# Token stage: double-buffered PSUM for the weighted sums and token scores, with the ones column of x supplied from DRAM

A Trainium2 kernel in raw Bass, reviewed for correctness before it was run.

## The reference

~~~python
import numpy as np
import jax
import jax.numpy as jnp
def _softmax(x, axis=-1):
    return jax.nn.softmax(x, axis=axis)
def _gelu(x):
    return jax.nn.gelu(x, approximate=True)
def _silu(x):
    return jax.nn.silu(x)
def _sigmoid(x):
    return jax.nn.sigmoid(x)
def _layernorm(x, axis=-1, eps=1e-05):
    m = jnp.mean(x, axis=axis, keepdims=True)
    v = jnp.var(x, axis=axis, keepdims=True)
    return (x - m) / jnp.sqrt(v + eps)
def _scatter_add(tgt, idx, src, axis=0):
    return tgt.at[idx].add(src)
def _segment_sum(src, seg, n):
    return jax.ops.segment_sum(src, seg, n)
kernel_name = 'mk_xattn_seq_d1_seqx_r2_543892'
def setup_inputs(seed: int=0):
    np.random.seed(seed)
    _w = jnp.asarray
    def _rec_inputs():
        import jax
        import jax.numpy as jnp
        _rk = jax.random.key(seed)
        x = -0.0001548 + 1 * jax.random.normal(jax.random.fold_in(_rk, 1), (2, 1024, 640), jnp.float32)
        _lenS = 1024 - jax.random.randint(jax.random.fold_in(_rk, 7), (2,), 0, max(1, 1024 // 4) + 1, jnp.int32)
        _lenS2 = 2048 - jax.random.randint(jax.random.fold_in(_rk, 8), (2,), 0, max(1, 2048 // 4) + 1, jnp.int32)
        _ctx_768P = jax.random.normal(jax.random.fold_in(_rk, 11), (2, 16, 384), jnp.float32)
        _ctx_768c = jax.random.dirichlet(jax.random.fold_in(_rk, 511), 0.3 * jnp.ones((16,), jnp.float32), (2, 2048))
        _ctx_768t = jnp.einsum('bsk,bkd->bsd', _ctx_768c, _ctx_768P)
        _ctx_768t = _ctx_768t * jax.lax.rsqrt(jnp.mean(jnp.square(_ctx_768t)) + 1e-12) * 0.953939
        ctx_768 = 0.00141353 + 0.998943 * (_ctx_768t + 0.3 * jax.random.normal(jax.random.fold_in(_rk, 611), (2, 2048, 384), jnp.float32))
        return (x, ctx_768)
    x, ctx_768 = _rec_inputs()
    def _L0_xattn_setup():
        import jax, jax.numpy as jnp
        import numpy as np
        HEADS = 8
        NUM_TOKENS = 4
        CROSS_ATTENTION_DIM = 384
        def _mha(q, k, v, heads=HEADS):
            B, Sq, H = q.shape
            Sk = k.shape[1]
            d = H // heads
            qh = q.reshape(B, Sq, heads, d).transpose(0, 2, 1, 3)
            kh = k.reshape(B, Sk, heads, d).transpose(0, 2, 1, 3)
            vh = v.reshape(B, Sk, heads, d).transpose(0, 2, 1, 3)
            scores = jnp.einsum('bhqd,bhkd->bhqk', qh, kh) * jnp.asarray(d, q.dtype) ** (-0.5)
            probs = jax.nn.softmax(scores, axis=-1)
            out = jnp.einsum('bhqk,bhkd->bhqd', probs, vh)
            return out.transpose(0, 2, 1, 3).reshape(B, Sq, H)
        key = jax.random.key(seed)
        ks = jax.random.split(key, 10)
        B, S, H, CAD, T = (4, 512, 640, CROSS_ATTENTION_DIM, NUM_TOKENS)
        sc = 0.02
        return {'hidden_states': jax.random.normal(ks[0], (B, S, H), jnp.float32), 'encoder_hidden_states': jax.random.normal(ks[1], (B, 77 + T, CAD), jnp.float32), 'Wq': jax.random.normal(ks[2], (H, H), jnp.float32) * sc, 'Wk': jax.random.normal(ks[3], (CAD, H), jnp.float32) * sc, 'Wv': jax.random.normal(ks[4], (CAD, H), jnp.float32) * sc, 'Wq_ca': jax.random.normal(ks[5], (T, H), jnp.float32) * sc, 'Wk_ca': jax.random.normal(ks[6], (CAD, H), jnp.float32) * sc, 'Wv_ca': jax.random.normal(ks[7], (CAD, H), jnp.float32) * sc, 'Wout': jax.random.normal(ks[8], (H, H), jnp.float32) * sc, 'b_out': jnp.zeros((H,), jnp.float32)}
    _L0_xattn_all = _L0_xattn_setup()
    _L0_xattn_in = {k: v for k, v in _L0_xattn_all.items() if k in ('Wq', 'Wk', 'Wv', 'Wq_ca', 'Wk_ca', 'Wv_ca', 'Wout', 'b_out')}
    del _L0_xattn_all
    return {'x': x, 'ctx_768': ctx_768, 'L0_xattn_Wq': _L0_xattn_in['Wq'], 'L0_xattn_Wk': _L0_xattn_in['Wk'], 'L0_xattn_Wv': _L0_xattn_in['Wv'], 'L0_xattn_Wq_ca': _L0_xattn_in['Wq_ca'], 'L0_xattn_Wk_ca': _L0_xattn_in['Wk_ca'], 'L0_xattn_Wv_ca': _L0_xattn_in['Wv_ca'], 'L0_xattn_Wout': _L0_xattn_in['Wout'], 'L0_xattn_b_out': _L0_xattn_in['b_out']}
def reference(x, ctx_768, L0_xattn_Wq, L0_xattn_Wk, L0_xattn_Wv, L0_xattn_Wq_ca, L0_xattn_Wk_ca, L0_xattn_Wv_ca, L0_xattn_Wout, L0_xattn_b_out):
    import jax
    import jax.numpy as jnp
    def _L0_xattn_ref(hidden_states, encoder_hidden_states, Wq, Wk, Wv, Wq_ca, Wk_ca, Wv_ca, Wout, b_out):
        import jax, jax.numpy as jnp
        import numpy as np
        HEADS = 8
        NUM_TOKENS = 4
        CROSS_ATTENTION_DIM = 384
        def _mha(q, k, v, heads=HEADS):
            B, Sq, H = q.shape
            Sk = k.shape[1]
            d = H // heads
            qh = q.reshape(B, Sq, heads, d).transpose(0, 2, 1, 3)
            kh = k.reshape(B, Sk, heads, d).transpose(0, 2, 1, 3)
            vh = v.reshape(B, Sk, heads, d).transpose(0, 2, 1, 3)
            scores = jnp.einsum('bhqd,bhkd->bhqk', qh, kh) * jnp.asarray(d, q.dtype) ** (-0.5)
            probs = jax.nn.softmax(scores, axis=-1)
            out = jnp.einsum('bhqk,bhkd->bhqd', probs, vh)
            return out.transpose(0, 2, 1, 3).reshape(B, Sq, H)
        residual = hidden_states
        unet_size = residual.shape[1]
        end_pos = encoder_hidden_states.shape[1] - NUM_TOKENS
        enc = encoder_hidden_states[:, :end_pos, :]
        ca = encoder_hidden_states[:, end_pos:, :]
        query = hidden_states @ Wq
        keyt = enc @ Wk
        valt = enc @ Wv
        hs = _mha(query, keyt, valt)
        ca_q1 = jnp.einsum('btc,th->bch', ca, Wq_ca)
        indices = np.linspace(0, CROSS_ATTENTION_DIM - 1, unet_size).astype(np.int64)
        ca_q1 = ca_q1[:, indices, :]
        ca_hs1 = _mha(ca_q1, residual, residual)
        ca_q2 = ca_hs1 @ Wq
        ca_k2 = ca @ Wk_ca
        ca_v2 = ca @ Wv_ca
        ca_hs2 = _mha(ca_q2, ca_k2, ca_v2)
        out = hs + ca_hs2
        out = out @ Wout + b_out
        out = out + residual
        return out
    x = _L0_xattn_ref(x, ctx_768, L0_xattn_Wq, L0_xattn_Wk, L0_xattn_Wv, L0_xattn_Wq_ca, L0_xattn_Wk_ca, L0_xattn_Wv_ca, L0_xattn_Wout, L0_xattn_b_out)
    return x
_drawn_inputs = setup_inputs
def setup_inputs(seed=0):
    import zlib
    import numpy as np
    out = dict(_drawn_inputs(seed))
    spreads = {'L0_xattn_b_out': (0.0, 0.1)}
    factors = {'L0_xattn_Wq': 8.0, 'L0_xattn_Wk': 8.0, 'L0_xattn_Wq_ca': 8.0, 'L0_xattn_Wk_ca': 8.0}
    for name, (base, spread) in spreads.items():
        noise = np.random.default_rng([zlib.crc32(name.encode()), seed]).standard_normal(out[name].shape)
        drawn = base * np.exp(spread * noise) if base else spread * noise
        out[name] = jnp.asarray(drawn.astype(out[name].dtype))
    for name, factor in factors.items():
        out[name] = (out[name] * factor).astype(out[name].dtype)
    return out
~~~

## The kernel before

This version passed the check below.

Parts that the change does not touch are left out, as marked.

~~~python
from contextlib import ExitStack
import concourse.bass as bass
from concourse import mybir
import numpy as np
F32 = mybir.dt.float32
F32R = mybir.dt.float32r
ALU = mybir.AluOpType
ACT = mybir.ActivationFunctionType
AX = mybir.AxisListType.X
P = 128
B, SQ, HID = 2, 1024, 640
SKV, CD, NT = 2048, 384, 4
SK = SKV - NT
NH = 8
D = HID // NH
SCALE = float(D) ** -0.5
MC, KC = HID // P, CD // P
HT = NH * NT
K3 = 3 * HT
CH = 512
HALF = HID // 2
KT = SKV // P
LASTK = SK - (KT - 1) * P
ST = SQ // P
G = B * NH
DA = D + 1
LO_A = P - D
LO_B = D - LO_A
SHIFT = D + LO_B
VW_AT = (5, 6)
MAX_FROM = 7
PB = 4
PF = 4
MXN = ST * SKV // CH
PIECES = (2, 3, 2, 3, 3, 2, 3, 3, 2, 3, 3, 3)
POOL_T = (4,)
SPLIT_AT = 1
# ... lines 38 to 41 left out
class Scope:
    def __init__(self, nc, stack):
        self.nc, self.stack = nc, stack
    def sb(self, name, shape, dt=F32):
        return self.stack.enter_context(self.nc.sbuf_tensor(name, shape, dt))
    def psum(self, name, shape, dt=F32):
        return self.stack.enter_context(self.nc.psum_tensor(name, shape, dt))
    def sem(self, name):
        return self.stack.enter_context(self.nc.semaphore(name))
class Heads:
# ... lines 52 to 89 left out
    def fill_ones(self, pool, p):
        pool.memset(self.kb[p][3 * 32:SHIFT + 1, :].bitcast(F32), 1.0).then_inc(self.kb_ones, 1)
        pool.wait_ge(self.kb_ones, p + 1)
        pool.memset(self.v_s[p][0][:, :, D:DA].bitcast(F32), 1.0).then_inc(self.v_ones, 1)
        pool.memset(self.v_s[p][1][:, :, D:DA].bitcast(F32), 0.0).then_inc(self.v_ones, 1)
    def load_a(self, sp, scratch, i, p):
        r = lambda off, n: bass.ds((2 * i + p) * D + off, n)
# ... lines 97 to 118 left out
    def split_v(self, pool, scratch, i, p):
# ... lines 120 to 125 left out
        pool.tensor_tensor(hi[:, :, 0:D], src, self.one[:, :, None].to_broadcast([P, KT, D]),
                           ALU.mult).then_inc(self.vh_done, 1)
        pool.wait_ge(self.vh_done, g + 1)
        pool.tensor_tensor(lo[:, :, 0:D], src, hi[:, :, 0:D].bitcast(F32),
# ... lines 130 to 148 left out
    def top(self, dve, i, p):
# ... lines 150 to 152 left out
        dve.wait_ge(self.mtop_done, g + 1)
        dve.tensor_scalar(self.mneg[:, p, :], self.mtop[:, p, :], -1.0, None, ALU.mult).then_inc(self.neg_done, 1)
        dve.wait_ge(self.neg_done, g + 1)
    def invert(self, dve, p, count):
        dve.wait_ge(self.den_in[p], count * 16)
        dve.reciprocal(self.rden[p][:], self.den[p][:]).then_inc(self.rden_done[p], 1)
    def spread(self, eng, scratch, i, p):
        g = 2 * i + p
# ... lines 161 to 164 left out
        eng.dma_start(scratch["rden"][bass.ds(g, 1), :].rearrange("o (p j) -> p (o j)", p=P),
                      self.rden[p][:]).then_inc(self.rden_out, 16)
        eng.wait_ge(self.rden_out, (g + 1) * 16)
        eng.wait_ge(self.norm_done, g + 1)
# ... lines 169 to 178 left out
def project(nc, kept, w, d, scratch):
    NS = SKV // CH
    NQ = SQ // CH
    RING = 3
    with ExitStack() as stack:
# ... lines 184 to 221 left out
        NJ = len(jobs)
# ... lines 223 to 230 left out
        NSP, NR = len(split_jobs), len(ring_jobs)
# ... lines 232 to 234 left out
        with nc.Block() as block:
# ... lines 236 to 286 left out
            def _(act):
                for i in range(RING):
                    act.sem_inc(ring_out[i], 32)
                def split_ctx(b, c):
                    act.wait_ge(ctx_in[c % 2], (b * (NS // 2) + c // 2 + 1) * 16)
                    act.wait_ge(full, b * NJ + read_ctx(c - 2))
                    act.activation(ctx_s[c % 2][0][:], ctx_f[c % 2][:, 0], ACT.Copy).then_inc(ctx_hi, 1)
                def split_x(b, q):
                    act.wait_ge(x_in, (b * NQ + q + 1) * 16)
                    act.wait_ge(full, b * NJ + read_x(q - 1))
                    act.activation(x_s[0][:], x_f[:, 0], ACT.Copy).then_inc(x_hi, 1)
                def split_ca(b):
                    act.wait_ge(ca_in, (b + 1) * 16)
                    act.wait_ge(full, b * NJ + NJ)
                    act.activation(ca[0:K3, :], ca_f[0:K3, 0:NH * CD], ACT.Copy).then_inc(ca_hi, 1)
                for n, (name, stage) in enumerate(stages):
                    act.wait_ge(w_in[n], 16)
                    act.activation(w[name][0][:], stage, ACT.Copy).then_inc(w_hi, 1)
                with act.Fori(0, B) as b:
                    nr = 0
                    split_ctx(b, 0)
                    split_x(b, 0)
                    for n, (kind, c, m) in enumerate(jobs):
# ... lines 310 to 318 left out
                        if kind == "u":
                            dst = u_all[0:K3, bass.ds(b * SQ + c * CH, CH)]
                            act.activation(dst, banks[n % 8][0:K3, :], ACT.Copy).then_inc(hi_done, 1)
                        else:
                            act.wait_ge(ring_out[nr % RING], (b * (NR // RING) + nr // RING + 1) * 32)
                            act.activation(ring[nr % RING][0][:], banks[n % 8][:], ACT.Copy).then_inc(hi_done, 1)
                            nr += 1
            @block.vector
            def _(dve):
# ... lines 328 to 337 left out
                def split_ca(b):
                    dve.wait_ge(ca_hi, b + 1)
                    rows = slice(HT, 2 * HT)
                    dve.tensor_tensor(ca[rows, :], ca_f[rows, 0:NH * CD], ca[rows, :].bitcast(F32),
                                      ALU.subtract).then_inc(ca_lo, 1)
                for n, (name, stage) in enumerate(stages):
# ... lines 344 to 347 left out
                with dve.Fori(0, B) as b:
# ... lines 349 to 351 left out
                    for n, (kind, c, m) in enumerate(jobs):
# ... lines 353 to 373 left out
                        if kind == "u":
                            dst = u_all[2 * HT:K3, bass.ds(b * SQ + c * CH, CH)]
                            dve.tensor_tensor(dst, bank[2 * HT:K3, :], dst.bitcast(F32),
                                              ALU.subtract).then_inc(done, 1)
                        else:
# ... lines 379 to 384 left out
                    dve.wait_ge(top_done, b * 2 + 1)
                    dve.tensor_scalar(kept["ntop"][:, bass.ds(b, 1), :], top[:, None, :], -1.0, None,
                                      ALU.mult).then_inc(top_done, 1)
                    dve.wait_ge(top_done, b * 2 + 2)
            @block.tensor
            def _(pe):
# ... lines 391 to 393 left out
                with pe.Fori(0, B) as b:
                    for n, (kind, c, m) in enumerate(jobs):
# ... lines 396 to 401 left out
                        if kind == "m":
                            hc, u = m
                            if (hc, u) == (0, 0):
                                pe.wait_ge(ca_lo, b + 2)
                                pe.wait_ge(done, b * NJ + last["u", NQ - 1] + 1 + 8)
                            at = hc // KC * CD + hc % KC
                            pe.matmul(bank[:], ca[0:K3, at:at + (P - 1) * KC + 1:KC],
                                      u_all[0:K3, bass.ds(b * SQ + u * CH, CH)], start=True, stop=True
                                      ).then_inc(full, 1)
                            continue
                        nk = {"k": KC, "v": KC, "q": MC, "u": MC}[kind]
                        mm = None
                        for k in range(nk):
                            if kind == "k":
# ... lines 416 to 429 left out
                            for i, (a, y) in enumerate(pairs):
                                mm = pe.matmul(to, a, y, start=k == 0 and i == 0, stop=k == nk - 1 and i == 2)
                        mm.then_inc(full, 1)
def tokens(nc, kept, heads_at, d, scratch):
    with ExitStack() as stack:
        s = Scope(nc, stack)
        wqT = s.sb("wqT", [P, MC, HID])
        wout = wqT
        wkca = s.sb("wkca", [P, KC, HID])
        wvca = s.sb("wvca", [P, KC, HID])
        caT = s.sb("caT", [P, KC, B * NT])
        mask = s.sb("mask", [P, MC, NH])
        tok = [s.sb(f"tok{i}", [P, MC, B * NT]) for i in range(2)]
        bd = [s.sb(f"bd{i}", [P, MC, B, NH, NT]) for i in range(2)]
        ca_f = s.sb("ca_f", [P, NH * CD])
        ca = [s.sb("ca0", [P, NH * CD], F32R), kept["ca1"]]
        xn = [s.sb(f"xn{b}", [P, ST, NH, DA]) for b in range(B)]
        onehot = ca_f[:, 0:SQ]
        p1 = [s.sb(f"p1_{i}", [P, 2, CD]) for i in range(3)]
        raw = [s.sb(f"raw{i}", [DA, CD]) for i in range(2)]
        rden = s.sb("tk_rden", [P, 2, KC])
        s2 = s.sb("s2", [P, B, KC, HT])
        t2 = s.sb("t2", [P, B, KC * NH])
        r2 = s.sb("r2", [P, B, KC * NH])
        p2 = s.sb("p2", [P, B, KC, HT])
        f_ps = [s.psum(f"f_ps{i}", [P, CH]) for i in range(2)]
        s_ps = [s.psum(f"s_ps{i}", [P, 2, CH]) for i in range(2)]
        acc_ps = s.psum("acc_ps", [DA, CH])
        t_ps = s.psum("t_ps", [P, KC, HT + 2])
        small_in, wqT_in, wout_in = s.sem("tk_small_in"), s.sem("tk_wqT_in"), s.sem("tk_wout_in")
        tok_full, tok_done, bd_done = s.sem("tk_tok_full"), s.sem("tk_tok"), s.sem("tk_bd")
        wk2_in, wk2_full, wk2_done = s.sem("tk_wk2_in"), s.sem("tk_wk2_full"), s.sem("tk_wk2")
        vw_full, vw_done = s.sem("tk_vw_full"), s.sem("tk_vw")
        ca_in, ca_hi, ca_lo = s.sem("tk_ca_in"), s.sem("tk_ca_hi"), s.sem("tk_ca_lo")
        pairs = ST // 2
        xn_in = [[s.sem(f"tk_xn_in{b}_{j}") for j in range(pairs)] for b in range(B)]
        oh_in = s.sem("tk_onehot_in")
        xn_ones = s.sem("tk_xn_ones")
        ntop_in = [s.sem(f"tk_ntop_in{b}") for b in range(B)]
        s_full, e_done, pv_done = s.sem("tk_s_full"), s.sem("tk_exp"), s.sem("tk_pv")
        raw_done, t_full = s.sem("tk_raw"), s.sem("tk_t_full")
        step = s.sem("tk_step")
        d2_done, e2_done, p2_done = s.sem("tk_d2"), s.sem("tk_e2"), s.sem("tk_p2")
        g_full, g_done = s.sem("tk_g_full"), s.sem("tk_g_done")
        idx = gather_index()
        spans = []
        for c in range(KC):
            q = np.flatnonzero(idx // P == c)
            lo, hi = int(q[0]), int(q[-1]) + 1
            cuts = [lo, CH, hi] if lo < CH < hi else [lo, hi]
            spans += [(c, a, z) for a, z in zip(cuts, cuts[1:])]
        order = (1, 0)
        heads = [(b, h) for b in order for h in range(NH)]
        rows = lambda a: a.rearrange("(m p) n -> p m n", p=P)
        at = heads_at
        at.mx_ps = f_ps
        def maxima(k):
            k -= MAX_FROM * pairs
            return [k] if 0 <= k < MXN else []
        with nc.Block() as block:
            @block.sync
            def _(sp):
                xv = d["x"].rearrange("b (t p) (h d) -> b p t h d", p=P, d=D)
                def shift(b):
                    for h in range(NH):
                        row = ca[b][K3:K3 + 1, h * CD:(h + 1) * CD].rearrange("o (p c) -> o p c", c=KC)
                        sp.dma_start(row.bitcast(F32), kept["ntop"][:, b, h * KC:(h + 1) * KC].bitcast(F32)
                                     ).then_inc(ntop_in[b], 16)
                def values(b):
                    for t in range(ST):
                        sp.dma_start(xn[b][:, t, :, 0:D], xv[b, :, t]).then_inc(xn_in[b][t // 2], 16)
                shift(1)
                values(1)
                sp.dma_start(wkca[:], rows(d["wkca"])).then_inc(small_in, 16)
                sp.dma_start(caT[:], rows(d["caT"])).then_inc(small_in, 16)
                sp.dma_start(mask[:], rows(d["mask"])).then_inc(small_in, 16)
                sp.dma_start(wvca[:], rows(d["wvca"])).then_inc(small_in, 16)
                sp.dma_start(kept["wk2"][:], d["wk2_frame"]).then_inc(wk2_in, 16)
                sp.dma_start(wqT[:], rows(d["wqT"])).then_inc(wqT_in, 16)
                sp.dma_start(ca_f[0:K3, :], d["caBD"][0]).then_inc(ca_in, 16)
                shift(0)
                sp.wait_ge(wk2_full, 1)
                sp.dma_start(wout[:], rows(d["wout"])).then_inc(wout_in, 16)
                at.load_a(sp, scratch, 0, 0)
                values(0)
                sp.wait_ge(ca_lo, 1)
                sp.dma_start(onehot, d["onehot"]).then_inc(oh_in, 16)
                sp.wait_ge(at.kb_ones, 1)
                at.load_b(sp, scratch, 0, 0)
                at.load_a(sp, scratch, 0, 1)
                at.shift(sp, 0, 0)
            @block.gpsimd
            def _(pool):
                for b in order:
                    pool.memset(xn[b][:, :, :, D:DA], 1.0).then_inc(xn_ones, 1)
                pool.wait_ge(xn_ones, B)
                at.fill_ones(pool, 0)
                pool.memset(at.one[:], 1.0).then_inc(at.one_done, 1)
                pool.wait_ge(at.v_ones, 2)
                pool.wait_ge(at.one_done, 1)
                at.split_v(pool, scratch, 0, 0)
            @block.scalar
            def _(act):
                def raw_out(n):
                    act.wait_ge(pv_done, (n + 1) * pairs)
                    if n >= 2:
                        act.wait_ge(t_full, n - 1)
                    act.activation(raw[n % 2][:], acc_ps[:, 0:CD], ACT.Copy).then_inc(raw_done, 1)
                for n, (b, h) in enumerate(heads):
                    for j in range(pairs):
                        k = n * pairs + j
                        act.wait_ge(s_full, k + 1)
                        if k >= 3:
                            act.wait_ge(pv_done, k - 2)
                        act.activation(p1[k % 3][:], s_ps[k % 2][:, :, 0:CD], ACT.Exp,
                                       scale=SCALE).then_inc(e_done, 1)
                        if j == 1 and n:
                            raw_out(n - 1)
                    if n == 3:
                        act.wait_ge(ca_in, 16)
                        act.activation(ca[0][0:K3, :], ca_f[0:K3, :], ACT.Copy).then_inc(ca_hi, 1)
                    if n in VW_AT:
                        i = VW_AT.index(n)
                        act.wait_ge(vw_full, i + 1)
                        for u in range(2):
                            act.activation(kept["vw"][:, i, u * HALF:(u + 1) * HALF], f_ps[u][0:HT, 0:HALF],
                                           ACT.Copy).then_inc(vw_done, 1)
                raw_out(len(heads) - 1)
                for i, b in enumerate(order):
                    act.wait_ge(d2_done, i + 1)
                    act.activation(s2[:, b], s2[:, b], ACT.Exp, scale=SCALE).then_inc(e2_done, 1)
            @block.vector
            def _(dve):
                steps = [0]
                def chained(ins):
                    steps[0] += 1
                    ins.then_inc(step, 1)
                    dve.wait_ge(step, steps[0])
                def fold(n):
                    b, h = heads[n]
                    dve.wait_ge(t_full, n + 1)
                    chained(dve.reciprocal(rden[:, n % 2, :], t_ps[:, :, HT]))
                    for c in range(KC):
                        r = rden[:, n % 2, c:c + 1]
                        if h == 0:
                            chained(dve.tensor_scalar(s2[:, b, c, :], t_ps[:, c, 0:HT], r, None, ALU.mult))
                        else:
                            chained(dve.scalar_tensor_tensor(out=s2[:, b, c, :], in0=t_ps[:, c, 0:HT], scalar=r,
                                                             in1=s2[:, b, c, :], op0=ALU.mult, op1=ALU.add))
                def center(b):
                    v = s2[:, b].rearrange("p c (h t) -> p (c h) t", t=NT)
                    chained(dve.tensor_reduce(t2[:, b, :], v, AX, ALU.max))
                    dve.tensor_tensor(v, v, t2[:, b, :, None].to_broadcast([P, KC * NH, NT]),
                                      ALU.subtract).then_inc(d2_done, 1)
                def weigh(i, b):
                    v = s2[:, b].rearrange("p c (h t) -> p (c h) t", t=NT)
                    dve.wait_ge(e2_done, i + 1)
                    chained(dve.tensor_reduce(t2[:, b, :], v, AX, ALU.add))
                    chained(dve.reciprocal(r2[:, b, :], t2[:, b, :]))
                    dve.tensor_tensor(p2[:, b].rearrange("p c (h t) -> p (c h) t", t=NT), v,
                                      r2[:, b, :, None].to_broadcast([P, KC * NH, NT]), ALU.mult).then_inc(p2_done, 1)
                for i in range(2):
                    dve.wait_ge(tok_full, i + 1)
                    dve.tensor_copy(tok[i][:], f_ps[i][:, 0:MC * B * NT].rearrange("p (m t) -> p m t", m=MC)
                                    ).then_inc(tok_done, 1)
                dve.wait_ge(small_in, 64)
                dve.wait_ge(tok_done, 2)
                for i in range(2):
                    for b in range(B):
                        t = tok[i][:, :, None, b * NT:(b + 1) * NT].to_broadcast([P, MC, NH, NT])
                        own = mask[:, :, :, None].to_broadcast([P, MC, NH, NT])
                        dve.tensor_tensor(bd[i][:, :, b], t, own, ALU.mult).then_inc(bd_done, 1)
                dve.wait_ge(wk2_full, 1)
                dve.wait_ge(wk2_in, 16)
                for b in range(B):
                    dve.tensor_copy(kept["wk2"][0:D, b, :, 0:HT],
                                    f_ps[0][0:D, :].rearrange("p (h b n) -> p b h n", h=NH, b=B)[:, b]
                                    ).then_inc(wk2_done, 1)
                for k in range(len(heads) * pairs):
                    n, j = divmod(k, pairs)
                    if n == 4 and j == 0:
                        dve.wait_ge(ca_hi, 1)
                        r = slice(HT, 2 * HT)
                        dve.tensor_tensor(ca[0][r, :], ca_f[r, :], ca[0][r, :].bitcast(F32),
                                          ALU.subtract).then_inc(ca_lo, 1)
# ... lines 615 to 620 left out
                fold(len(heads) - 1)
                for b in order:
                    center(b)
                for i, b in enumerate(order):
                    weigh(i, b)
                for i, b in enumerate(order):
                    dve.wait_ge(g_full, i + 1)
                    dve.tensor_copy(kept["p2g"][:, b, :], s_ps[b][0:HT].rearrange("p u n -> p (u n)")
                                    ).then_inc(g_done, 1)
                dve.wait_ge(g_done, B)
            @block.tensor
            def _(pe):
                def fold_tokens():
                    pe.wait_ge(small_in, 64)
                    for i, wt in enumerate((wkca, wvca)):
                        for m in range(MC):
                            for c in range(KC):
                                mm = pe.matmul(f_ps[i][:, m * B * NT:(m + 1) * B * NT], wt[:, c, m * P:(m + 1) * P],
                                               caT[:, c, :], start=c == 0, stop=c == KC - 1)
                        mm.then_inc(tok_full, 1)
                def fold_keys():
                    pe.wait_ge(wqT_in, 16)
                    pe.wait_ge(bd_done, 2 * B)
                    for h in range(NH):
                        for m in range(MC):
                            mm = pe.matmul(f_ps[0][0:D, h * B * HT:(h + 1) * B * HT], wqT[:, m, h * D:(h + 1) * D],
                                           bd[0][:, m].rearrange("p b h t -> p (b h t)"),
                                           start=m == 0, stop=m == MC - 1)
                    mm.then_inc(wk2_full, 1)
                def fold_values(b):
                    pe.wait_ge(wout_in, 16)
                    if b:
                        pe.wait_ge(vw_done, 2 * b)
                    for u in range(2):
                        for m in range(MC):
                            mm = pe.matmul(f_ps[u][0:HT, 0:HALF], bd[1][:, m, b].rearrange("p h t -> p (h t)"),
                                           wout[:, m, u * HALF:(u + 1) * HALF], start=m == 0, stop=m == MC - 1)
                    mm.then_inc(vw_full, 1)
                def scores(k):
                    n, j = divmod(k, pairs)
                    b, h = heads[n]
                    if k % (NH * pairs) == 0:
                        pe.wait_ge(ntop_in[b], 16 * NH)
                        if b == 0:
                            pe.wait_ge(ca_lo, 1)
                    if k >= 2:
                        pe.wait_ge(e_done, k - 1)
                    for t in range(2):
                        st = 2 * j + t
                        mm = pe.matmul(s_ps[k % 2][:, t, 0:CD],
                                       kept["u"][0:K3 + 1, b * SQ + st * P:b * SQ + (st + 1) * P],
                                       ca[b][0:K3 + 1, h * CD:(h + 1) * CD], start=True, stop=True)
                    mm.then_inc(s_full, 1)
                def token_scores(n):
                    b, h = heads[n]
                    if n == 0:
                        pe.wait_ge(wk2_done, B)
                    pe.wait_ge(raw_done, n + 1)
                    if n:
                        pe.wait_ge(step, 4 * n)
                    for c in range(KC):
                        mm = pe.matmul(t_ps[:, c, :], raw[n % 2][:, c * P:(c + 1) * P],
                                       kept["wk2"][:, b, h, :], start=True, stop=True)
                    mm.then_inc(t_full, 1)
                pe.wait_ge(kept["u_ones"], 1)
                pe.wait_ge(xn_ones, B)
                total = len(heads) * pairs
                scores(0)
                for k in range(total):
                    n, j = divmod(k, pairs)
                    b, h = heads[n]
                    if k + 1 < total:
                        scores(k + 1)
                    if n == 0 or (b == 0 and h == 0):
                        pe.wait_ge(xn_in[b][j], 32)
                    pe.wait_ge(e_done, k + 1)
                    if j == 0 and n:
                        pe.wait_ge(raw_done, n)
                    for t in range(2):
                        mm = pe.matmul(acc_ps[:, 0:CD], xn[b][:, 2 * j + t, h, :], p1[k % 3][:, t, :],
                                       start=j == 0 and t == 0, stop=j == pairs - 1 and t == 1)
                    mm.then_inc(pv_done, 1)
                    for m in maxima(k):
                        if m == 0:
                            pe.wait_ge(vw_done, 2 * B)
                        at.score_piece(pe, 0, 0, m)
                    if k == 3:
                        fold_tokens()
                    if k == 5:
                        fold_keys()
                    if j == 1 and n:
                        token_scores(n - 1)
                    if j == 0 and n in VW_AT:
                        i = VW_AT.index(n)
                        if i == 0:
                            pe.wait_ge(wk2_done, B)
                        fold_values(i)
                token_scores(len(heads) - 1)
                pe.wait_ge(oh_in, 16)
                for i, b in enumerate(order):
                    pe.wait_ge(p2_done, i + 1)
                    for c, a, z in spans:
                        mm = pe.matmul(s_ps[b][0:HT, a // CH, a % CH:a % CH + z - a], p2[:, b, c, :],
                                       onehot[:, a:z], start=True, stop=True)
                    mm.then_inc(g_full, 1)
def attend(nc, at, wout, d, scratch):
    with ExitStack() as stack:
# ... lines 728 to 730 left out
        wout_f = s.sb("wout_f", [P, MC, HID])
        prob = [s.sb(f"prob{i}", [P, SQ]) for i in range(PF)]
        ph = [s.sb(f"prob_hi{i}", [P, SQ], F32R) for i in range(PB)]
        pl = [s.sb(f"prob_lo{i}", [P, SQ], F32R) for i in range(PB)]
        s_ps = [s.psum(f"at_s_ps{i}", [P, SQ]) for i in range(2)]
        o_ps = s.psum("at_o_ps", [DA, SQ])
        at.mx_ps = [s.psum(f"at_mx_ps{i}", [P, CH]) for i in range(2)]
        s_full, e_done, ph_done = s.sem("at_s_full"), s.sem("at_exp"), s.sem("at_ph")
        pl_dve, pl_pool = s.sem("at_pl_dve"), s.sem("at_pl_pool")
# ... lines 740 to 742 left out
        STEPS = 2 * KT
        LASTP = G // 2 - 1
# ... lines 745 to 760 left out
        with nc.Block() as block:
# ... lines 762 to 786 left out
            def _(pool):
# ... lines 788 to 808 left out
                pool.wait_ge(wout_in, 16)
                one = at.one[:, :, None].to_broadcast([P, MC, HID])
                pool.tensor_tensor(wout[0][:], wout_f[:], one, ALU.mult).then_inc(wout_hi, 1)
                pool.wait_ge(wout_hi, 1)
                pool.tensor_tensor(wout[1][:], wout_f[:], wout[0][:].bitcast(F32), ALU.subtract).then_inc(wout_lo, 1)
# ... lines 814 to 816 left out
            def _(act):
                def exp(i, j, before=None, between=lambda: None):
                    n, r = i * STEPS + j, keys(j % KT)
                    act.wait_ge(s_full, n + 1)
                    if j >= PF:
                        wait_low(act, i, j - PF)
                    elif before is not None:
                        wait_low(act, before, j - PF + STEPS)
                    act.activation(prob[j % PF][0:r, :], s_ps[j % 2][0:r, :], ACT.Exp, scale=SCALE
# ... lines 826 to 828 left out
                    act.wait_ge(pv_done, n + 1)
                    act.activation(ph[j % PB][0:r, :], prob[j % PF][0:r, :], ACT.Copy).then_inc(ph_done, 1)
                def take(i, p):
                    g = 2 * i + p
                    act.wait_ge(pv_done, PB + (g + 1) * KT)
                    act.wait_ge(at.hs_out[p], (i + 1) * 16)
                    act.activation(o_raw[p][:], o_ps[:], ACT.Copy).then_inc(at.o_act, 1)
                def body(i, last):
                    for j in range(STEPS):
                        ends = j % KT == KT - 1
                        between = (lambda: take(i, j // KT)) if ends else (lambda: None)
                        if j + 2 < STEPS:
                            exp(i, j + 2, between=between)
# ... lines 842 to 878 left out
            def _(pe):
                def scores(i, j, between):
# ... lines 881 to 889 left out
                    for a, y, first in ((ka[p], qa[p], True), (kb[p], qb[p], False)):
# ... lines 891 to 894 left out
                        if first:
                            between()
                    mm.then_inc(s_full, 1)
                def values(i, j, between):
                    n = i * STEPS + j
# ... lines 900 to 906 left out
                    for m, (a, y) in enumerate(((hi, ph), (lo, ph), (hi, pl))):
# ... lines 908 to 911 left out
                        if m < 2:
                            between()
                    mm.then_inc(pv_done, 1)
                def body(i, last):
                    for j in range(STEPS):
# ... lines 917 to 936 left out
def output(nc, kept, at, wout, d, scratch, out):
    with ExitStack() as stack:
        s = Scope(nc, stack)
        bias = s.sb("o_bias", [P, HID])
        p2 = [s.sb(f"o_p2_{p}", [HT, P]) for p in range(2)]
        hs_f = [s.sb(f"o_hs_f{p}", [P, MC, P]) for p in range(2)]
        hs_s = [(s.sb(f"o_hs_hi{p}", [P, MC, P], F32R), s.sb(f"o_hs_lo{p}", [P, MC, P], F32R)) for p in range(2)]
        x_t = [s.sb(f"o_x{p}", [P, HID]) for p in range(2)]
        o_t = [s.sb(f"o_o{p}", [P, HID]) for p in range(2)]
        ps = [s.psum(f"o_ps{p}", [P, 2, CH]) for p in range(2)]
        bias_in = s.sem("o_bias_in")
        hs_in = [s.sem(f"o_hs_in{p}") for p in range(2)]
# ... lines 949 to 954 left out
        C = 2
        hs_v = scratch["hs"].rearrange("(b m p) q -> b p m q", m=MC, p=P)
        PAIRS = ST // 2
        def pairs(eng, body, first=lambda: None, second=lambda: None):
            body(0, 0, False)
            first()
# ... lines 961 to 966 left out
        with nc.Block() as block:
# ... lines 968 to 993 left out
            def _(act):
                def split(b, i, p):
                    act.wait_ge(hs_in[p], (b * PAIRS + i + 1) * 16)
                    act.wait_ge(full, b * ST + 2 * i + p + 1)
                    act.activation(hs_s[p][0][:], hs_f[p][:], ACT.Copy).then_inc(hi, 1)
                def body(b, i, last):
                    for p in range(2):
# ... lines 1001 to 1036 left out
            def _(pe):
                def body(b, i, last):
                    for p in range(2):
# ... lines 1040 to 1048 left out
                        for u in range(2):
                            mm = pe.matmul(ps[p][:, u, 0:HALF], p2[p][:], kept["vw"][:, b, u * HALF:(u + 1) * HALF],
                                           start=False, stop=True)
                        mm.then_inc(full, 1)
                pe.sem_inc(full, C)
                pairs(pe, body)
def program(nc, d, out):
    dram = lambda name, shape: nc.dram_tensor(name, shape, F32, kind="Internal").ap()
    scratch = {
        "kh": dram("k_hi_d", [B * HID, SKV]), "kl": dram("k_lo_d", [B * HID, SKV]),
        "qh": dram("q_hi_d", [B * HID, SQ]), "ql": dram("q_lo_d", [B * HID, SQ]),
        "v": dram("v_d", [G, P, KT * D]), "hs": dram("heads_d", [B * HID, SQ]), "rden": dram("rden_d", [G, SQ]),
    }
    with ExitStack() as stack:
        s = Scope(nc, stack)
        kept = {
            "u": s.sb("u", [3 * HT + 1, B * SQ], F32R),
            "wk2": s.sb("wk2", [DA, B, NH, HT + 2]),
            "vw": s.sb("vw", [HT, B, HID]),
            "p2g": s.sb("p2g", [HT, B, SQ]),
            "u_ones": s.sem("u_ones"),
            "ca1": s.sb("ca1", [P, NH * CD], F32R),
            "ntop": s.sb("ntop", [P, B, NH * KC], F32R),
        }
        with ExitStack() as inner:
            ws = Scope(nc, inner)
            pair = lambda n, k, c: (ws.sb(f"{n}_hi", [P, k, c], F32R), ws.sb(f"{n}_lo", [P, k, c], F32R))
            w = {"wq": pair("wq", MC, HID), "wk": pair("wk", KC, HID), "wv": pair("wv", KC, HID),
                 "wqca": pair("wqca", MC, K3)}
            project(nc, kept, w, d, scratch)
        at = Heads(s)
        tokens(nc, kept, at, d, scratch)
        wout = (s.sb("wout_hi", [P, MC, HID], F32R), s.sb("wout_lo", [P, MC, HID], F32R))
        attend(nc, at, wout, d, scratch)
        output(nc, kept, at, wout, d, scratch, out.rearrange("b s n -> (b s) n"))
def layouts(x, ctx, Wq, Wk, Wv, Wq_ca, Wk_ca, Wv_ca, Wout, b_out):
    ca = ctx[:, SK:, :]
    wqca = np.zeros((NH, D, 3, NH, NT), Wq_ca.dtype)
    ca_bd = np.zeros((B, 3, NH, NT, NH, CD), ctx.dtype)
    for h in range(NH):
        for r in range(3):
            wqca[h, :, r, h, :] = Wq_ca[:, h * D:(h + 1) * D].T
            ca_bd[:, r, h, :, h, :] = ca
    mask = np.zeros((NH, D, NH), np.float32)
    for h in range(NH):
        mask[h, :, h] = 1
    frame = np.zeros((DA, B, NH, HT + 2), np.float32)
    frame[D, :, :, HT] = 1
    onehot = np.zeros((P, SQ), np.float32)
    onehot[gather_index() % P, np.arange(SQ)] = 1
    return {
        "x": x, "xT": x.transpose(0, 2, 1), "ctxT": ctx.transpose(0, 2, 1),
        "wq": Wq, "wqT": Wq.T, "wk": Wk, "wv": Wv, "wkca": Wk_ca, "wvca": Wv_ca, "wout": Wout,
        "bias": b_out.reshape(1, HID), "caT": ca.transpose(2, 0, 1).reshape(CD, B * NT),
        "wqca": wqca.reshape(HID, 3 * HT), "caBD": ca_bd.reshape(B, 3 * HT, NH * CD),
        "mask": mask.reshape(HID, NH), "wk2_frame": frame, "onehot": onehot,
    }
def kernel(x, ctx_768, L0_xattn_Wq, L0_xattn_Wk, L0_xattn_Wv, L0_xattn_Wq_ca, L0_xattn_Wk_ca,
           L0_xattn_Wv_ca, L0_xattn_Wout, L0_xattn_b_out):
    import concourse.bacc as bacc
    from concourse.bass_utils import run_bass_kernel_spmd
    a = [np.asarray(v) for v in (x, ctx_768, L0_xattn_Wq, L0_xattn_Wk, L0_xattn_Wv, L0_xattn_Wq_ca,
                                 L0_xattn_Wk_ca, L0_xattn_Wv_ca, L0_xattn_Wout, L0_xattn_b_out)]
    nc = bacc.Bacc("TRN2", target_bir_lowering=False, num_devices=1)
    arrays, d = {}, {}
    for name, v in layouts(*a).items():
        arrays[f"in_{name}"] = np.ascontiguousarray(v)
        d[name] = nc.dram_tensor(f"in_{name}", v.shape, mybir.dt.from_np(v.dtype), kind="ExternalInput").ap()
    out = nc.dram_tensor("out", (B, SQ, HID), F32, kind="ExternalOutput").ap()
    program(nc, d, out)
    r = run_bass_kernel_spmd(nc, [arrays], core_ids=[0])
    return r.results[0]["out"]
~~~

## The change

The token stage had one accumulator bank and one token-score bank, so the tensor engine stalled on every head until ScalarE had copied the accumulator out. The change packs one accumulator (384 columns) and one token-score area (102 columns) into each of two PSUM banks, alternating by head parity. The tensor engine can then start the next head while the last one is being evacuated, and the waits are relaxed by one head. The ones column beside each head of x now arrives in a prepared `x_ones` input, which removes the GpSimd memsets and makes the load contiguous.

~~~diff
--- before.py
+++ after.py
@@ -453,19 +453,19 @@
         r2 = s.sb("r2", [P, B, KC * NH])
         p2 = s.sb("p2", [P, B, KC, HT])
         f_ps = [s.psum(f"f_ps{i}", [P, CH]) for i in range(2)]
         s_ps = [s.psum(f"s_ps{i}", [P, 2, CH]) for i in range(2)]
-        acc_ps = s.psum("acc_ps", [DA, CH])
-        t_ps = s.psum("t_ps", [P, KC, HT + 2])
+        acc_t = [s.psum(f"acc_t_ps{i}", [P, CH]) for i in range(2)]
+        acc_ps = [a[0:DA, 0:CD] for a in acc_t]
+        t_ps = [a[:, CD:CD + KC * (HT + 2)].rearrange("p (c n) -> p c n", c=KC) for a in acc_t]
         small_in, wqT_in, wout_in = s.sem("tk_small_in"), s.sem("tk_wqT_in"), s.sem("tk_wout_in")
         tok_full, tok_done, bd_done = s.sem("tk_tok_full"), s.sem("tk_tok"), s.sem("tk_bd")
         wk2_in, wk2_full, wk2_done = s.sem("tk_wk2_in"), s.sem("tk_wk2_full"), s.sem("tk_wk2")
         vw_full, vw_done = s.sem("tk_vw_full"), s.sem("tk_vw")
         ca_in, ca_hi, ca_lo = s.sem("tk_ca_in"), s.sem("tk_ca_hi"), s.sem("tk_ca_lo")
         pairs = ST // 2
         xn_in = [[s.sem(f"tk_xn_in{b}_{j}") for j in range(pairs)] for b in range(B)]
         oh_in = s.sem("tk_onehot_in")
-        xn_ones = s.sem("tk_xn_ones")
         ntop_in = [s.sem(f"tk_ntop_in{b}") for b in range(B)]
         s_full, e_done, pv_done = s.sem("tk_s_full"), s.sem("tk_exp"), s.sem("tk_pv")
         raw_done, t_full = s.sem("tk_raw"), s.sem("tk_t_full")
         step = s.sem("tk_step")
@@ -488,17 +488,17 @@
             return [k] if 0 <= k < MXN else []
         with nc.Block() as block:
             @block.sync
             def _(sp):
-                xv = d["x"].rearrange("b (t p) (h d) -> b p t h d", p=P, d=D)
+                xv = d["x_ones"].rearrange("b (t p) (h d) -> b p t h d", p=P, d=DA)
                 def shift(b):
                     for h in range(NH):
                         row = ca[b][K3:K3 + 1, h * CD:(h + 1) * CD].rearrange("o (p c) -> o p c", c=KC)
                         sp.dma_start(row.bitcast(F32), kept["ntop"][:, b, h * KC:(h + 1) * KC].bitcast(F32)
                                      ).then_inc(ntop_in[b], 16)
                 def values(b):
                     for t in range(ST):
-                        sp.dma_start(xn[b][:, t, :, 0:D], xv[b, :, t]).then_inc(xn_in[b][t // 2], 16)
+                        sp.dma_start(xn[b][:, t], xv[b, :, t]).then_inc(xn_in[b][t // 2], 16)
                 shift(1)
                 values(1)
                 sp.dma_start(wkca[:], rows(d["wkca"])).then_inc(small_in, 16)
                 sp.dma_start(caT[:], rows(d["caT"])).then_inc(small_in, 16)
@@ -519,11 +519,8 @@
                 at.load_a(sp, scratch, 0, 1)
                 at.shift(sp, 0, 0)
             @block.gpsimd
             def _(pool):
-                for b in order:
-                    pool.memset(xn[b][:, :, :, D:DA], 1.0).then_inc(xn_ones, 1)
-                pool.wait_ge(xn_ones, B)
                 at.fill_ones(pool, 0)
                 pool.memset(at.one[:], 1.0).then_inc(at.one_done, 1)
                 pool.wait_ge(at.v_ones, 2)
                 pool.wait_ge(at.one_done, 1)
@@ -533,9 +530,9 @@
                 def raw_out(n):
                     act.wait_ge(pv_done, (n + 1) * pairs)
                     if n >= 2:
                         act.wait_ge(t_full, n - 1)
-                    act.activation(raw[n % 2][:], acc_ps[:, 0:CD], ACT.Copy).then_inc(raw_done, 1)
+                    act.activation(raw[n % 2][:], acc_ps[n % 2], ACT.Copy).then_inc(raw_done, 1)
                 for n, (b, h) in enumerate(heads):
                     for j in range(pairs):
                         k = n * pairs + j
                         act.wait_ge(s_full, k + 1)
@@ -567,15 +564,15 @@
                     dve.wait_ge(step, steps[0])
                 def fold(n):
                     b, h = heads[n]
                     dve.wait_ge(t_full, n + 1)
-                    chained(dve.reciprocal(rden[:, n % 2, :], t_ps[:, :, HT]))
+                    chained(dve.reciprocal(rden[:, n % 2, :], t_ps[n % 2][:, :, HT]))
                     for c in range(KC):
                         r = rden[:, n % 2, c:c + 1]
                         if h == 0:
-                            chained(dve.tensor_scalar(s2[:, b, c, :], t_ps[:, c, 0:HT], r, None, ALU.mult))
+                            chained(dve.tensor_scalar(s2[:, b, c, :], t_ps[n % 2][:, c, 0:HT], r, None, ALU.mult))
                         else:
-                            chained(dve.scalar_tensor_tensor(out=s2[:, b, c, :], in0=t_ps[:, c, 0:HT], scalar=r,
+                            chained(dve.scalar_tensor_tensor(out=s2[:, b, c, :], in0=t_ps[n % 2][:, c, 0:HT], scalar=r,
                                                              in1=s2[:, b, c, :], op0=ALU.mult, op1=ALU.add))
                 def center(b):
                     v = s2[:, b].rearrange("p c (h t) -> p (c h) t", t=NT)
                     chained(dve.tensor_reduce(t2[:, b, :], v, AX, ALU.max))
@@ -675,16 +672,15 @@
                     b, h = heads[n]
                     if n == 0:
                         pe.wait_ge(wk2_done, B)
                     pe.wait_ge(raw_done, n + 1)
-                    if n:
-                        pe.wait_ge(step, 4 * n)
+                    if n >= 2:
+                        pe.wait_ge(step, 4 * (n - 1))
                     for c in range(KC):
-                        mm = pe.matmul(t_ps[:, c, :], raw[n % 2][:, c * P:(c + 1) * P],
+                        mm = pe.matmul(t_ps[n % 2][:, c, :], raw[n % 2][:, c * P:(c + 1) * P],
                                        kept["wk2"][:, b, h, :], start=True, stop=True)
                     mm.then_inc(t_full, 1)
                 pe.wait_ge(kept["u_ones"], 1)
-                pe.wait_ge(xn_ones, B)
                 total = len(heads) * pairs
                 scores(0)
                 for k in range(total):
                     n, j = divmod(k, pairs)
@@ -693,12 +689,12 @@
                         scores(k + 1)
                     if n == 0 or (b == 0 and h == 0):
                         pe.wait_ge(xn_in[b][j], 32)
                     pe.wait_ge(e_done, k + 1)
-                    if j == 0 and n:
-                        pe.wait_ge(raw_done, n)
+                    if j == 0 and n >= 2:
+                        pe.wait_ge(raw_done, n - 1)
                     for t in range(2):
-                        mm = pe.matmul(acc_ps[:, 0:CD], xn[b][:, 2 * j + t, h, :], p1[k % 3][:, t, :],
+                        mm = pe.matmul(acc_ps[n % 2], xn[b][:, 2 * j + t, h, :], p1[k % 3][:, t, :],
                                        start=j == 0 and t == 0, stop=j == pairs - 1 and t == 1)
                     mm.then_inc(pv_done, 1)
                     for m in maxima(k):
                         if m == 0:
@@ -1093,12 +1089,14 @@
     for h in range(NH):
         mask[h, :, h] = 1
     frame = np.zeros((DA, B, NH, HT + 2), np.float32)
     frame[D, :, :, HT] = 1
+    x_ones = np.ones((B, SQ, NH, DA), x.dtype)
+    x_ones[:, :, :, 0:D] = x.reshape(B, SQ, NH, D)
     onehot = np.zeros((P, SQ), np.float32)
     onehot[gather_index() % P, np.arange(SQ)] = 1
     return {
-        "x": x, "xT": x.transpose(0, 2, 1), "ctxT": ctx.transpose(0, 2, 1),
+        "x": x, "x_ones": x_ones.reshape(B, SQ, NH * DA), "xT": x.transpose(0, 2, 1), "ctxT": ctx.transpose(0, 2, 1),
         "wq": Wq, "wqT": Wq.T, "wk": Wk, "wv": Wv, "wkca": Wk_ca, "wvca": Wv_ca, "wout": Wout,
         "bias": b_out.reshape(1, HID), "caT": ca.transpose(2, 0, 1).reshape(CD, B * NT),
         "wqca": wqca.reshape(HID, 3 * HT), "caBD": ca_bd.reshape(B, 3 * HT, NH * CD),
         "mask": mask.reshape(HID, NH), "wk2_frame": frame, "onehot": onehot,
~~~

## The check

The check is the build for the chip, then a run in the instruction-level simulator with its race detector on. The run must end, and the outputs must be finite and agree with the reference within bounds. The ways it can end:

A. it passes
B. a data race: two accesses to the same memory (SBUF, PSUM or DRAM) that nothing orders, a PSUM bank conflict among them
C. a semaphore race: a wait that different increments can meet, or an increment or clear that is not ordered with a wait and can change what the wait sees
D. deadlock or hang: instructions wait on each other for ever, whether the build finds the cycle, the simulator stops, or the run times out
E. NaN or inf turns up in an output or on the way
F. wrong values: finite, but they differ from the reference by more than the check allows
G. a read of memory that was never written or still holds another tile's data, or an access out of bounds
H. the build refuses the kernel: no space, an operand or instruction that the hardware rules do not allow, or a check of the builder such as low-precision accumulation
I. the chip stops the program with an error

## The review, before the run

**PSUM layout.** `f_ps` takes 2 banks, `s_ps` 4 and `acc_t` 2, which is all 8, the same total as before. In each `acc_t` bank, columns 0:384 hold the sums and 384:486 hold the 3×34 token scores. That fits in 512, and no matmul crosses a bank.

**Written-bits.** The group for head n is open in bank n%2. While it is open, `token_scores(n - 1)` issues `start=True` matmuls into the other bank. The group of head n-1 is closed by then, so no partial sum loses its bits. A later `start=True` clears bits, not data, so the token scores survive in columns 384:486. Safe.

**Accumulator against ScalarE.** `acc(n)` reuses the bank read by `raw_out(n-2)`. The wait `pe.wait_ge(raw_done, n - 1)` covers exactly that. `token_scores(n)` waits `raw_done >= n + 1`. Safe.

**Token scores against DVE, by address.** `fold` makes four `step` increments, so `step >= 4*(n-1)` means folds 0..n-2 are done. `token_scores(n)` overwrites the area last read by `fold(n-2)`. Safe.

**Accumulator against DVE, by bank.** This place deserves the least trust. `fold(n-2)` reads `t_ps[n % 2]`, and `acc(n)` writes `acc_ps[n % 2]`. These are different columns of the same bank and the same quadrants.

With n=2:
- `token_scores(0)` is issued at k=5, and `fold(0)` then runs on VectorE, reading bank 0.
- PE goes on through k=6 and k=7, and at k=8 writes `acc_ps[0]` in bank 0.
- The PE waits on that path are `e_done >= 9` and `raw_done >= 1`, both raised by ScalarE. ScalarE's own waits in this stretch are `s_full` and `pv_done`, both raised by PE.
- No VectorE increment made after `fold(0)` reaches PE before k=8.
- The `step` wait first appears in `token_scores(2)` at k=13, for 4. The wait `if n >= 2` skips `token_scores(1)` at k=9 altogether.

So `fold(0)` and `acc(2)` are unordered in the same bank and quadrants. The pattern repeats for later heads. From k=28 the maxima pieces may add some ordering through their buffers, but heads 2..6 have none.

The same gap leaves `fold(n-2)` unordered with `raw_out(n)`, where VectorE and ScalarE read one bank. The Trainium skill's page "PSUM — Partial Sum Buffer" says that two engines in the same bank and quadrant collide even at disjoint columns, reads against reads included, and that guarding must be by bank and quadrant. The old code kept `acc_ps` and `t_ps` in separate banks, so the question did not arise.

In time there is some slack: about two loop trips separate `token_scores(n-2)` from `acc(n)`, and a fold is four short instructions. A checker that flags only actual overlap might see none. One that works from ordering will flag it. The needed wait would be `step >= 4*(n-1)` before the first matmul of `acc(n)`.

**Deadlock.** `raw_out(n-1)` needs `pv_done >= 4n`, met by k=4n-1, and `t_full >= n-2`. `token_scores(n-1)` needs `raw_done >= n`, and ScalarE reaches that after the exp of k=4n+1, whose scores were issued at k=4n. The `step` waits look back two heads. No cycle.

**raw and p1 reuse.** `raw_out(n)` waits `t_full >= n-1`, so `token_scores(n-2)` has read `raw[n % 2]`. The three-deep `p1` waits are unchanged.

**x_ones.** The shape is (B, SQ, 8·81). The view `"b (t p) (h d) -> b p t h d"` with d=81 matches `xn[b][:, t]`, and all 81 columns are written, so dropping the memset leaves nothing unwritten. Each `xn_in` semaphore takes two DMAs, 32 in all, and is waited at 32. `xn_ones` is removed everywhere visible.

**GpSimd start.** `fill_ones` was behind only GpSimd's own `xn_ones` wait, so starting earlier drops no cross-engine edge.

**Numerics.** The arithmetic is unchanged; the ones are exact.

Chances: A 0.28, B 0.63, C 0.02, D 0.02, E 0.01, F 0.01, G 0.01, H 0.015, I 0.005.
Forecast: B.

## The result

The version failed with a data race.

~~~text
PsumBankConflict: PSUM bank conflict (core 0): PE WRITE(acc_t_ps0) and the earlier DVE READ(acc_t_ps0) both use PSUM bank 6, partitions 0-31, and nothing orders them: the earlier instruction is DVE instruction #258 and engine PE is only synchronized with DVE instructions through #254. Two engines may not access one 2048-byte PSUM bank within the same 32-partition quadrant at the same time, reads included and whether or not their bytes overlap (here partitions 0-127 on DVE and 0-80 on PE): the bank is one single-ported RAM per partition and the hardware does not arbitrate. On trn2 the NEFF runs to completion and NRT reports TRAINIUM_NC_ERROR_TYPE_PSUM_COLLISION (NRT_EXEC_COMPLETED_WITH_ERR, code 1004), a colliding read can return corrupted data and a colliding Activation or DVE write is mostly dropped; measured for every pairing of a PE write, an Activation read or write and a DVE read or write in one block, clean across quadrants and across banks. Order the two with a semaphore wait, or put them on different banks. (neuron-cc's scheduler fences such pairs, in a pass concourse does not run; Tile serializes the accesses to each PSUM bank.)
Prior Instruction I-2814 : DVE TensorScalarPtr wait:S[tk_step]>=3 out=[dt.float32@s2_set+160:[[192, 128], [1, 32]]] in=[dt.float32@acc_t_ps0_set+452:[[512, 128], [1, 32]], dt.float32@tk_rden_set+2:[[6, 128], [1, 1]]] op0=AluOpType.mult reverse0=False op1=AluOpType.bypass reverse1=False apply_transpose=False is_tensor_scalar_addr=False is_scalar_tensor_tensor=False is_tensor_tensor_scan=False negate_second_output=False  update:S[tk_step]++1
Current Instruction I-3185 :  PE Matmult wait:S[tk_raw]>=1 out=[dt.float32@acc_t_ps0_set:[[512, 81], [1, 384]]] in=[dt.float32@p1_2_set:[[768, 128], [1, 384]], dt.float32@xn1_set+162:[[5184, 128], [1, 81]]] start_tensor_calc=True stop_tensor_calc=False tile_size=(128, 128) tile_position=(0, 0) 
~~~

## The repair

A later version passed the same check. Against the failing version:

~~~diff
--- before.py
+++ after.py
@@ -667,37 +667,36 @@
                         mm = pe.matmul(s_ps[k % 2][:, t, 0:CD],
                                        kept["u"][0:K3 + 1, b * SQ + st * P:b * SQ + (st + 1) * P],
                                        ca[b][0:K3 + 1, h * CD:(h + 1) * CD], start=True, stop=True)
                     mm.then_inc(s_full, 1)
                 def token_scores(n):
                     b, h = heads[n]
                     if n == 0:
                         pe.wait_ge(wk2_done, B)
                     pe.wait_ge(raw_done, n + 1)
-                    if n >= 2:
-                        pe.wait_ge(step, 4 * (n - 1))
                     for c in range(KC):
                         mm = pe.matmul(t_ps[n % 2][:, c, :], raw[n % 2][:, c * P:(c + 1) * P],
                                        kept["wk2"][:, b, h, :], start=True, stop=True)
                     mm.then_inc(t_full, 1)
                 pe.wait_ge(kept["u_ones"], 1)
                 total = len(heads) * pairs
                 scores(0)
                 for k in range(total):
                     n, j = divmod(k, pairs)
                     b, h = heads[n]
                     if k + 1 < total:
                         scores(k + 1)
                     if n == 0 or (b == 0 and h == 0):
                         pe.wait_ge(xn_in[b][j], 32)
                     pe.wait_ge(e_done, k + 1)
                     if j == 0 and n >= 2:
                         pe.wait_ge(raw_done, n - 1)
+                        pe.wait_ge(step, 4 * (n - 1))
                     for t in range(2):
                         mm = pe.matmul(acc_ps[n % 2], xn[b][:, 2 * j + t, h, :], p1[k % 3][:, t, :],
                                        start=j == 0 and t == 0, stop=j == pairs - 1 and t == 1)
                     mm.then_inc(pv_done, 1)
                     for m in maxima(k):
                         if m == 0:
                             pe.wait_ge(vw_done, 2 * B)
                         at.score_piece(pe, 0, 0, m)
                     if k == 3:
~~~

## Which parts matter

Each of these was run through the same check:

- only the part of the repair at lines 676 to 677 (from `if n >= 2:`) of the failing version: failed with a data race, as before
- only the part of the repair at lines 695 to 695 (from `for t in range(2):`) of the failing version: passed the check

## Why

**The fault.** The change moved the weighted sums and the token scores of one head parity into one bank. The lines are `acc_ps = [a[0:DA, 0:CD] for a in acc_t]` and `t_ps = [a[:, CD:CD + KC * (HT + 2)]...]`. The columns are disjoint, 0:384 and 384:486, so the waits were chosen per area:

- For the sums, `pe.wait_ge(raw_done, n - 1)` orders PE after ScalarE's copy.
- For the scores, `pe.wait_ge(step, 4 * (n - 1))` in `token_scores` orders PE after VectorE's fold.

No wait in the printed code orders the sums of head n after the fold of head n-2, which reads the same bank. Before the change `acc_ps` and `t_ps` were separate tensors in separate banks, so that order was not needed.

**The two instructions.** The printed operands identify both.

- The PE matmul waits `S[tk_raw]>=1`, so n-1 = 1 and n = 2. Its `start_tensor_calc=True` puts it at j = 0, t = 0, which is k = 8. `p1_2` agrees (8 % 3 = 2), and so does `xn1_set+162` (h = 2, 2·81 = 162). It writes columns 0:384 of `acc_t_ps0`.
- The VectorE instruction reads `acc_t_ps0_set+452`. Since 384 + 2·34 = 452, that is chunk c = 2 of the token scores. It writes `s2_set+160`, which is 96 + 64, so b = 1 and c = 2. The scalar at `tk_rden+2` has n % 2 = 0. With `wait:S[tk_step]>=3` it is the fourth and last instruction of `fold(0)`.

**The order of events.** PE issues `token_scores(0)` at k = 5, and `fold(0)` may run from then on. PE continues through k = 6 and 7 and reaches k = 8 having waited only on ScalarE increments. The first `step` wait on PE stands in `token_scores(2)`, at k = 13. The message says that PE is synchronized with VectorE only through #254, while the read is #258. A fold is four instructions, so this fits #255 to #258 being `fold(0)` and #254 the last `wk2_done` copy. That numbering is an inference, because the call of `fold` stands in lines left out.

**The repair.** The added `pe.wait_ge(step, 4 * (n - 1))` before the first sum of head n removes the fault. Each fold adds four to `step`, so the value means folds 0 to n-2 are done. At n = 2 it waits for 4, which is all of `fold(0)`. The added line alone, at line 695, passed.

This is a real cure: VectorE's last read of the bank completes before PE writes it. It also covers ScalarE. `raw_out(n)` waits for `pv_done` from those matmuls, so its read now comes after `fold(n-2)` as well.

It did not block: both versions with it passed. `fold(n-2)` needs `token_scores(n-2)`, issued at k = 4n-3, before the wait at k = 4n. The two-bank overlap survives, because `fold(n-1)` uses the other bank.

Removing the wait from `token_scores` (lines 676 to 677) has nothing to do with the cure. On its own it failed as before. With the new wait it is redundant: head n's sums start before `token_scores(n)` in PE order and wait for the same value. The `x_ones` input and the dropped memsets play no part.

**Not settled.** The message shows missing order, not that the two accesses overlap in time. Whether heads after 2 would also be reported was not run; the same lines serve them.

## On a chip

Yes, if the two accesses meet in time: the Trainium skill's page "PSUM — Partial Sum Buffer" says the hardware does not arbitrate, the run ends with status 1004, and a colliding read mostly returns wrong data, here the scores going into `s2`. Nothing shown tells whether `fold(0)` would still be running when PE reaches k = 8, so the harm depends on timing.

## The review in hindsight

The review was right. The deciding step was to leave addresses and ask again per bank: "`fold(n-2)` reads `t_ps[n % 2]`, and `acc(n)` writes `acc_ps[n % 2]`". It then went through the waits on PE's path to k = 8 and found that "No VectorE increment made after `fold(0)` reaches PE before k=8".

The reported pair is the one it worked out, in the same tensor and at the same trip. Its proposed wait, `step >= 4*(n-1)` before the first matmul of `acc(n)`, is the line that passed alone.

It kept 0.28 for a pass, and noted that about two loop trips separate `token_scores(n-2)` from `acc(n)`, so that a checker of actual overlap might see none. The message argues from order alone ("nothing orders them"), so that slack did not count.

One bound is slightly loose. It says heads 2 to 6 get no ordering from the maxima pieces, but at k = 28 those pieces come after the sum's matmul in the loop body, so the first sum of head 7 gets none from them either. The forecast does not depend on it.

## What to carry to other kernels

When two PSUM areas are packed into one bank, redo every ordering argument per bank and 32-partition quadrant, reads against reads included; disjoint columns do not prevent a collision. For the first write into the reused bank, list each engine that last touched any column of it and find the wait that covers that engine. A wait that guards one area may stand too late in program order for the other: here the wait in `token_scores` came too late, and the same wait added at the start of the head's sums was the part that passed alone.
